# A change to a kernel

A Trainium2 kernel in raw Bass. Each change is traced through the code before it is run; then its result is given, and at the end why.

## The inputs

From the reference program:

~~~python
kernel_name = 'mk_prb_d2_jaxref_r8_a6f717'
~~~

The reference program's inputs, by name, type and shape:

~~~text
L0_attn_hidden_states: float32 [4, 512, 256]
L0_attn_Wq: float32 [256, 256]
L0_attn_Wk: float32 [256, 256]
L0_attn_Wv: float32 [256, 256]
L0_attn_Wo: float32 [256, 256]
L0_attn_gate: float32 [1, 16, 1, 1]
L0_ffn_gate_w: float32 [8, 256]
L0_ffn_gate_proj: float32 [8, 176, 256]
L0_ffn_up_proj: float32 [8, 176, 256]
L0_ffn_down_proj: float32 [8, 256, 176]
L1_attn_log_decay: float32 [16]
L1_attn_Wq: float32 [256, 256]
L1_attn_Wk: float32 [256, 256]
L1_attn_Wv: float32 [256, 256]
L1_attn_Wo: float32 [256, 256]
L1_attn_Wg1: float32 [256, 16]
L1_attn_Wg2: float32 [16, 256]
L1_attn_norm_w: float32 [256]
L1_ffn_w_router: float32 [256, 8]
L1_ffn_w_gate: float32 [8, 256, 512]
L1_ffn_w_up: float32 [8, 256, 512]
L1_ffn_w_down: float32 [8, 512, 256]
~~~

## The kernel

This version passes the check below. Parts that the changes do not touch are left out, as marked.

~~~python
from contextlib import ExitStack
import concourse.bass as bass
from concourse import mybir
F32 = mybir.dt.float32
F32R = mybir.dt.float32r
BF16 = mybir.dt.bfloat16
U32 = mybir.dt.uint32
I32 = mybir.dt.int32
ALU = mybir.AluOpType
ACT = mybir.ActivationFunctionType
AX_X = mybir.AxisListType.X
P = 128
BATCHES = 4
SEQ = 512
TOK = BATCHES * SEQ
TILES = SEQ // P
D = 256
KT = D // P
HEADS = 16
HD = D // HEADS
HG = 4
GROUPS = HEADS // HG
HH = HEADS // KT
EPS = 1e-5
E = 8
# ... lines 26 to 29 left out
BLOCKS = 2 * TOK // P + E - 1
# ... lines 31 to 36 left out
VW = 32
MW = HH * (HD + 1)
# ... lines 39 to 42 left out
def three(nc, out, pairs, last=True, start=True):
    n = len(pairs)
    for i, (ah, al, bh, bl) in enumerate(pairs):
        nc.tensor.matmul(out, ah, bh, start=start and i == 0, stop=False, skip_group_check=True)
        nc.tensor.matmul(out, ah, bl, start=False, stop=False, skip_group_check=True)
        mm = nc.tensor.matmul(out, al, bh, start=False, stop=last and i == n - 1, skip_group_check=True)
    return mm
# ... lines 50 to 58 left out
    def __init__(self, nc, sb, sem, slots=1):
# ... lines 60 to 65 left out
        self.vare_done, self.rstd_done, self.xn_done = sem("ln_vare"), sem("ln_rstd"), sem("ln_xn")
# ... lines 67 to 96 left out
class Routing:
    def __init__(self, nc, sb, sem, slots=1):
# ... lines 99 to 101 left out
        self.logits, self.top = sb("rt_logits", [P, n, E]), sb("rt_top", [P, n, E])
        self.idx, self.idxf = sb("rt_idx", [P, n, E], U32), sb("rt_idxf", [P, n, 2])
        self.gap, self.w1, self.w2 = sb("rt_gap", [P, n]), sb("rt_w1", [P, n]), sb("rt_w2", [P, n])
        self.copied, self.top_done, self.gap_done = sem("rt_copied"), sem("rt_top"), sem("rt_gap")
# ... lines 106 to 116 left out
    def choose_pair(self, dve, b, source, hot):
        nc, at = self.nc, self.at(b)
        nc.vector.tensor_copy(self.logits[:, at, :], source).then_inc(self.copied, 1)
        dve.wait_ge(self.iota_in, 16)
        dve.wait_ge(self.copied, b + 1)
        for t in range(at.start, at.stop):
            nc.vector.max(self.top[:, t, :], self.logits[:, t, :]).then_inc(self.top_done, 1)
        dve.wait_ge(self.top_done, 2 * TILES * b + TILES)
        nc.vector.tensor_tensor(self.gap[:, at], self.top[:, at, 1], self.top[:, at, 0], ALU.subtract).then_inc(self.gap_done, 1)
        for t in range(at.start, at.stop):
            nc.vector.max_index(self.idx[:, t, :], self.top[:, t, :], self.logits[:, t, :]).then_inc(self.top_done, 1)
        dve.wait_ge(self.top_done, 2 * TILES * (b + 1))
        nc.vector.tensor_copy(self.idxf[:, at, :], self.idx[:, at, 0:2]).then_inc(self.indexed, 1)
        dve.wait_ge(self.indexed, b + 1)
        for i in range(2):
            nc.vector.tensor_tensor(hot[i][:, bass.ds(b * TILES, TILES), :], self.iota8[:, :, :],
                                    self.idxf[:, at, i:i + 1].to_broadcast((P, TILES, E)), ALU.is_equal).then_inc(self.chosen, 1)
    def weigh_pair(self, dve, b, wts):
        nc, at = self.nc, self.at(b)
        dve.wait_ge(self.exp_done, b + 1)
        nc.vector.tensor_scalar(self.w1[:, at], self.gap[:, at], 1.0, None, ALU.add).then_inc(self.weighed, 1)
        dve.wait_ge(self.weighed, 3 * b + 1)
        nc.vector.reciprocal(self.w2[:, at], self.w1[:, at]).then_inc(self.weighed, 1)
        dve.wait_ge(self.weighed, 3 * b + 2)
        nc.vector.tensor_copy(wts[0][:, bass.ds(b * TILES, TILES)], self.w2[:, at])
        nc.vector.tensor_tensor(wts[1][:, bass.ds(b * TILES, TILES)], self.w2[:, at], self.gap[:, at],
                                ALU.mult).then_inc(self.weighed, 1)
class Dispatch:
    def __init__(self, nc, sb, sem, hot, ps, inrow, inblk=None, ids=None, posi=None):
        self.nc, self.hot, self.ps, self.inrow = nc, hot, ps, inrow
        B, T = BLOCKS + 1, TOK // P
        self.causal, self.after, self.before = sb("causal", [P, P]), sb("after", [P, P]), sb("before", [P, 1])
# ... lines 149 to 152 left out
        self.ends, self.base, self.place = sb("ends", [P, E]), sb("base", [P, E]), sb("place", [P, T, E])
# ... lines 154 to 171 left out
    def prepare(self, dve):
        nc, routed = self.nc, self.routed
        dve.wait_ge(self.tables_in, 48)
        nc.vector.tensor_copy(self.causalb[:, :], self.causal[:, :]).then_inc(self.cast, 1)
        nc.vector.tensor_copy(self.afterb[:, :], self.after[:, :]).then_inc(routed, 1)
        nc.vector.tensor_scalar(self.p1[:, :], self.before[:, :], -1.0, float(P), ALU.mult, ALU.add).then_inc(routed, 1)
        nc.vector.tensor_scalar(self.iota[:, :], self.after[:, 0:BLOCKS + 1], 1.0, None, ALU.subtract).then_inc(routed, 1)
        dve.wait_ge(routed, 3)
        nc.vector.tensor_scalar(self.pad[:, :], self.iota[:, :], float(P), self.p1[:, 0:1], ALU.mult, ALU.add).then_inc(routed, 1)
        nc.vector.tensor_scalar(self.over[:, :], self.after[:, 0:TOK // P], float(P), float(P), ALU.mult,
                                ALU.subtract).then_inc(routed, 1)
    def pick(self, dve):
        self.nc.vector.tensor_tensor(self.picks[:, :, :], self.hot[0][:, :, :], self.hot[1][:, :, :], ALU.add).then_inc(self.cast, 1)
# ... lines 185 to 195 left out
    def positions(self, dve):
        nc, routed, T, B = self.nc, self.routed, TOK // P, BLOCKS + 1
        dve.wait_ge(self.rank_ps, 1)
        nc.vector.tensor_copy(self.counts[:, :], self.ps[:, T * E:(T + 1) * E]).then_inc(routed, 1)
# ... lines 200 to 208 left out
        nc.vector.tensor_tensor(self.base[:, :], self.ends[:, :], self.nblk[:, :], ALU.subtract).then_inc(routed, 1)
        dve.wait_ge(routed, 10)
        nc.vector.tensor_scalar(self.base[:, :], self.base[:, :], float(P), 1.0, ALU.mult, ALU.subtract).then_inc(routed, 1)
# ... lines 212 to 235 left out
        for q in range(4):
            j = slice(q * PAIRS // 4, (q + 1) * PAIRS // 4)
# ... lines 238 to 246 left out
    def invert(self, pe):
        pe.wait_ge(self.rows_done, 2)
        for j in range(PAIRS):
            if j % (PAIRS // 4) == 0:
                pe.wait_ge(self.rows_done, 3 + j // (PAIRS // 4))
            mm = self.nc.tensor.matmul(self.ps[:, 0:2 * (BLOCKS + 1)], self.inrow[:, j, :], self.ids[:, j, :],
# ... lines 253 to 255 left out
    def tables(self, dve):
        nc, routed, B = self.nc, self.routed, BLOCKS + 1
        inv, slot_id, slot_pad, put, take = self.inv, self.slot_id, self.slot_pad, self.put, self.take
        dve.wait_ge(self.invert_ps, 1)
        nc.vector.tensor_copy(inv[:, :], self.ps[:, 0:2 * B]).then_inc(routed, 1)
# ... lines 261 to 266 left out
        nc.vector.tensor_tensor(slot_id[:, :], slot_id[:, :], inv[:, 0:B], ALU.add).then_inc(routed, 1)
        dve.wait_ge(routed, 28)
        nc.vector.scalar_tensor_tensor(put[:, :], slot_id[:, :], 1.0, slot_pad[:, :], ALU.subtract, ALU.add).then_inc(self.put_done, 1)
# ... lines 270 to 289 stand in the diff
        def sb(name, shape, dt=F32):
            return ctx.enter_context(nc.sbuf_tensor("a_" + name, shape, dt))
        def ps(name, shape):
            return ctx.enter_context(nc.psum_tensor("a_" + name, shape, F32))
        def sem(name):
            return stage_semaphore(nc, keep, "a_" + name)
        def sems(name, n):
            return [sem(f"{name}{i}") for i in range(n)]
        xacc, mem, pos0, wts0 = keep["xacc"], keep["mem"], keep["pos0"], keep["wts0"]
        ident, cos, sin = sb("ident", [P, P]), sb("cos", [P, SEQ]), sb("sin", [P, SEQ])
        headmask = sb("headmask", [P, MW])
        w = sb("w", [P, E, W0])
        MIX, DOWN = 0, KT * 2 * F0
        wqk = [sb(f"wqk{i}", [P, KT, 2 * D], F32R) for i in range(2)]
# ... lines 304 to 317 stand in the diff
        halves = spare.bitcast(BF16)
        nblk = PAIRS * (BLOCKS + 1)
        inblk = halves[:, 0:nblk].rearrange("p (j n) -> p j n", j=PAIRS)
        ids = halves[:, nblk:3 * nblk].rearrange("p (j n) -> p j n", j=PAIRS)
        inrow = partsall[:, :, :, :].rearrange("p i k n -> p (i k n)")[:, 0:PAIRS * P].rearrange("p (j n) -> p j n", n=P)
        xg = [sb(f"xg{i}", [P, D]) for i in range(XSLOTS)]
        xgT = [sb(f"xgT{i}", [P, KT, P]) for i in range(2)]
# ... lines 325 to 340 stand in the diff
        v_stored, qf_stored, parts_stored = (sem(n) for n in ("v_st", "qf_st", "parts_st"))
        gathered, y_stored = sems("gathered", XSLOTS), sems("y_st", YSLOTS)
# ... lines 343 to 356 stand in the diff
        @block.sync
        def _(sp):
            def load_x(b):
# ... lines 360 to 370 stand in the diff
                    for i in range(3):
                        sp.wait_ge(part_done[i], 2 * n + 2)
                        sp.dma_start(scratch["parts"][n, i].rearrange("k p n -> p k n"), parts[i]).then_inc(parts_stored, 16)
            def down(b, _):
                sp.wait_ge(y_done, b + 1)
                sp.dma_start(scratch["ys0"][b * P:(b + 1) * P, :], y[b % YSLOTS][:, :]).then_inc(y_stored[b % YSLOTS], 16)
# ... lines 377 to 379 left out
            for dst, src in ((rawqk[:, :, 0:D], "Wq0"), (rawqk[:, :, D:2 * D], "Wk0"),
                             (rawv[:, :, 0:D], "Wv0"), (rawv[:, :, D:D + E], "router0")):
                sp.dma_start(dst, io[src].rearrange("(k p) n -> p k n", p=P)).then_inc(raw_in, 16)
            routing.load(sp, io)
# ... lines 384 to 402 stand in the diff
            for done, n in ((v_stored, 1), (qf_stored, 1), (parts_stored, 3)):
                sp.wait_ge(done, 16 * n * BATCHES)
        @block.gpsimd
        def _(pool):
            def gather(b):
# ... lines 408 to 410 left out
                nc.gpsimd.indirect_dma_start(xg[s][:, :], None, scratch["xn0"].rearrange("b s d -> (b s) d"),
                                             bass.IndirectOffsetOnAxis(ap=dispatch.take[:, b:b + 1], axis=0)).then_inc(gathered[s], 16)
            def turn(b, _):
                if b + XSLOTS < BLOCKS:
                    gather(b + XSLOTS)
            def rest(n, i):
                pool.wait_ge(part_done[0], 2 * n + i + 1)
                pool.wait_ge(features, 2 * n + i + 1)
                nc.gpsimd.tensor_tensor(qk[n][:, half(i), :], qk[n][:, half(i), :], parts[0][:, half(i), :],
                                        ALU.subtract).then_inc(rest_done, 1)
            def third(n, i):
                pool.wait_ge(part_done[1], 2 * n + i + 1)
                pool.wait_ge(parts_stored, 48 * n)
# ... lines 424 to 437 stand in the diff
                if b == 0:
# ... lines 439 to 448 stand in the diff
            walk({"light": light, "turn": turn})
        @block.scalar
# ... lines 451 to 460 stand in the diff
                    act.wait_ge(set_done, SET)
                if b >= 2:
                    act.wait_ge(h_ps, b - 1)
                nc.scalar.activation(h[b % 2][:, 0:F0], psM[:, b % 2, 0:F0], ACT.Silu).then_inc(silu_done, 1)
            def turn_h(b, _):
# ... lines 466 to 468 left out
                nc.scalar.activation(hT[b % 2][:, :, :].rearrange("p k n -> p (k n)"), psXH[:, 1, 0:2 * P], ACT.Copy).then_inc(hT_done, 1)
            def down(b, _):
                act.wait_ge(y_ps, b + 1)
                if b >= YSLOTS:
# ... lines 473 to 482 stand in the diff
                nc.scalar.activation(feat[:, half(i), :], feat[:, half(i), :], ACT.Exp).then_inc(exp_done, 1)
            def first(n, i):
                act.wait_ge(rotated, 2 * n + i + 1)
                act.wait_ge(parts_stored, 48 * n)
                if n == 0:
                    act.wait_ge(dispatch.invert_ps, 1)
                nc.scalar.activation(parts[0][:, half(i), :], qk[n][:, half(i), :], ACT.Copy).then_inc(part_done[0], 1)
            def second(n, i):
                act.wait_ge(rest_done, 2 * n + i + 1)
# ... lines 492 to 524 stand in the diff
            def moments(b):
                dve.wait_ge(x_in[b], 16)
                norm.moments(dve, b, xacc)
            def normalise(b):
                if b >= 2:
                    dve.wait_ge(xn_stored[b % 2], 16 * (b // 2))
                    dve.wait_ge(xT_ps, b - 1)
                norm.apply(dve, b, xacc, xn[b % 2])
            def split_w(i, w, raw):
                dve.wait_ge(w_hi, i + 1)
# ... lines 535 to 545 stand in the diff
                nc.vector.tensor_tensor(h[b % 2][:, 0:F0], h[b % 2][:, 0:F0], psM[:, b % 2, F0:2 * F0], ALU.mult).then_inc(mult_done, 1)
            def turn(b, _):
# ... lines 548 to 550 left out
                nc.vector.tensor_copy(xgT[b % 2][:, :, :].rearrange("p k n -> p (k n)"), psXH[:, 0, 0:KT * P]).then_inc(xgT_done, 1)
            def sine(n, i):
                if n == 0 and i == 0:
                    dve.wait_ge(consts_in, CONSTS)
                dve.wait_ge(qk_copied, 2 * n + i + 1)
                dve.wait_ge(rotated, 2 * n + i)
                for h in range(KT):
                    last = nc.vector.tensor_tensor(crossed[:, h, :], qk[n][:, 2 * i + 1 - h, :], sin[:, :], ALU.mult)
                last.then_inc(sined, 1)
            def cosine(n, i):
                dve.wait_ge(sined, 2 * n + i + 1)
                nc.vector.tensor_tensor(qk[n][:, half(i), :], qk[n][:, half(i), :],
                                        cos[:, :].unsqueeze(1).to_broadcast((P, KT, SEQ)), ALU.mult).then_inc(cosined, 1)
            def rotate(n, i):
                dve.wait_ge(cosined, 2 * n + i + 1)
                nc.vector.tensor_tensor(qk[n][:, 2 * i, :], qk[n][:, 2 * i, :], crossed[:, 0, :], ALU.subtract)
                nc.vector.tensor_tensor(qk[n][:, 2 * i + 1, :], qk[n][:, 2 * i + 1, :], crossed[:, 1, :], ALU.add).then_inc(rotated, 1)
                dve.wait_ge(rotated, 2 * n + i + 1)
                if i:
                    dve.wait_ge(kfT_ps, n)
                else:
                    dve.wait_ge(qf_stored, 16 * n)
                if n == 0:
                    dve.wait_ge(dispatch.invert_ps, 1)
                nc.vector.tensor_scalar(feat[:, half(i), :], qk[n][:, half(i), :], 0.0, None, ALU.min).then_inc(min_done, 1)
            def feature(n, i):
                dve.wait_ge(exp_done, 2 * n + i + 1)
                nc.vector.scalar_tensor_tensor(feat[:, half(i), :], qk[n][:, half(i), :], 0.0, feat[:, half(i), :],
                                               ALU.max, ALU.add).then_inc(features, 1)
            def memory(n):
                dve.wait_ge(memory_ps, n + 1)
                for k in range(KT):
                    nc.vector.tensor_tensor(mem[:, n * KT + k, :], psT[:, 0, MW * k:MW * (k + 1)], headmask[:, :],
                                            ALU.mult).then_inc(memory_copied, 1)
            def light(n, s):
                if s == 0:
                    sine(n, 0)
                elif s == 1:
                    cosine(n, 0)
                elif s == 2:
# ... lines 591 to 629 stand in the diff
        @block.tensor
# ... lines 631 to 637 stand in the diff
            def turn_x(b):
                pe.wait_ge(norm.xn_done, TILES * (b + 1))
                free("x", b)
                for t in range(TILES):
# ... lines 642 to 661 stand in the diff
                    c = slice((KT * (i % 2) + m) * P, (KT * (i % 2) + m + 1) * P)
# ... lines 663 to 679 stand in the diff
                        at = t % 2 * D + k * P
                        mm = nc.tensor.transpose(psT[:, t // 2, at:at + P], feat[:, KT + k, t * P:(t + 1) * P], ident[:, :])
# ... lines 682 to 700 stand in the diff
                if b == 0:
                    pe.wait_ge(qk_copied, 2 * BATCHES)
# ... lines 703 to 706 left out
                for k in range(KT):
                    mm = nc.tensor.transpose(psXH[:, 0, k * P:(k + 1) * P], xg[s][:, k * P:(k + 1) * P], ident[:, :])
                mm.then_inc(x_ps, 1)
            def mix(b, _):
                owner[b] = pe.value_load(dispatch.expert[0:1, b:b + 1], min_val=0, max_val=E - 1)
# ... lines 712 to 714 left out
                for k in range(KT):
                    at = MIX + k * 2 * F0
                    mm = nc.tensor.matmul(psM[:, b % 2, 0:2 * F0], xgT[b % 2][:, k, :],
# ... lines 718 to 720 left out
            def turn_h(b, _):
# ... lines 722 to 724 left out
                for k in range(2):
                    mm = nc.tensor.transpose(psXH[:, 1, k * P:(k + 1) * P], h[b % 2][:, k * P:(k + 1) * P], ident[:, :])
                mm.then_inc(h_ps, 1)
            def down(b, _):
# ... lines 729 to 731 left out
                else:
                    pe.wait_ge(routing.copied, BATCHES)
                for k, rows in enumerate((P, F0 - P)):
                    at = DOWN + k * D
                    mm = nc.tensor.matmul(psY[:, 0:D], hT[b % 2][0:rows, k, :],
                                          w[0:rows, bass.ds(owner[b], 1), at:at + D].rearrange("p a n -> p (a n)"),
                                          start=k == 0, stop=k == 1)
# ... lines 739 to 753 stand in the diff
            for i in range(3, 2 * BATCHES):
                project_qk(i)
            dispatch.invert(pe)
            walk({"light": light, "turn": turn, "mix": mix, "turn_h": turn_h, "down": down})
RW = E + HD
PSLOTS = 2
def middle(nc, io, scratch, keep):
    with ExitStack() as ctx:
        def sb(name, shape, dt=F32):
            return ctx.enter_context(nc.sbuf_tensor("b_" + name, shape, dt))
        def sem(name):
            return stage_semaphore(nc, keep, "b_" + name)
        def sems(name, n):
            return [sem(f"{name}{i}") for i in range(n)]
        xacc, mem, hot, wts = keep["xacc"], keep["mem"], keep["hot"], keep["wts"]
        decay, cdec = keep["decay"], keep["cdec"]
        pos0, wts0 = keep["pos0"], keep["wts0"]
# ... lines 771 to 773 left out
        vst = [sb(f"vst{g}", [P, TILES, HG * VW]) for g in range(GROUPS)]
# ... lines 775 to 779 left out
        norm, routing = Norm(nc, sb, sem), Routing(nc, sb, sem)
        sel = sb("sel", [P, HG * (HD + 1)])
        gates = sb("gates", [P, 2, HEADS])
        after, before = sb("after", [P, P]), sb("before", [P, 1])
        rel, causal = sb("rel", [P, P]), sb("causal", [P, P])
        ldrows, ldall = sb("ldrows", [P, KT]), sb("ldall", [P, HEADS])
        qdec, kdec = sb("qdec", [P, KT, P]), sb("kdec", [P, HEADS])
# ... lines 787 to 789 left out
        wqk = [sb(f"wqk{i}", [P, KT, 2 * D], F32R) for i in range(2)]
# ... lines 791 to 795 left out
        xn = combined
        combT = sb("combT", [P, KT, SEQ])
        kk = combT[:, :, :].rearrange("p k (t n) -> p (k t) n", n=D)
        xT = [sb(f"xT{i}", [P, KT, SEQ], F32R) for i in range(2)]
        half = sb("half", [P, KT, SEQ])
        parts = [sb(f"part{i}", [P, KT, SEQ], BF16) for i in range(3)]
        v32 = sb("v32", [P, TILES, HEADS, VW])
# ... lines 803 to 807 left out
        psM = ctx.enter_context(nc.psum_tensor("b_psM", [P, 2, SEQ], F32))
        psV = ctx.enter_context(nc.psum_tensor("b_psV", [P, SEQ], F32))
        psN = ctx.enter_context(nc.psum_tensor("b_psN", [P, SEQ], BF16))
        psX = ctx.enter_context(nc.psum_tensor("b_psX", [P, 2, SEQ], F32))
# ... lines 812 to 818 left out
        consts_in, weights_in, w_hi, w_lo, tables, masked, g_done, omg_done, padded = (
            sem(n) for n in ("consts_in", "weights_in", "w_hi", "w_lo", "tables", "masked", "g_done", "omg_done", "padded"))
        qf_in, heads_ps, recips, scaled, terms, combined_done = (
            sem(n) for n in ("qf_in", "heads_ps", "recips", "scaled", "terms", "combined"))
        combT_ps, combT_done, y_ps, residual_done, xT_ps, xhi, xlo = (
            sem(n) for n in ("combT_ps", "combT_done", "y_ps", "residual", "xT_ps", "xhi", "xlo"))
        xn_stored = keep["xn_stored"]
# ... lines 826 to 828 left out
        part_stored, stored = keep["part_stored"], keep["stored"]
        low_ps, low_done, lowT_ps, lowT_done, gate_ps, gate_done, kk_ps, kk_done, v_ps, v_done = (
            sem(n) for n in ("low_ps", "low", "lowT_ps", "lowT", "gate_ps", "gate", "kk_ps", "kk", "v_ps", "v"))
# ... lines 832 to 838 left out
        def loop(eng, attend, steps, ready=lambda: None):
# ... lines 840 to 856 left out
        def _(sp):
# ... lines 858 to 910 left out
            def store_xn(n):
                sp.wait_ge(norm.xn_done, TILES * n + TILES)
                sp.dma_start(scratch["xn1"][n].rearrange("(t p) d -> p t d", p=P), xn[:, :, :]).then_inc(xn_stored, 16)
# ... lines 914 to 931 left out
        def _(pool):
# ... lines 933 to 935 left out
            def combine(t):
                def step(n):
# ... lines 938 to 964 left out
            def rest(i):
                def step(n):
# ... lines 967 to 990 left out
        def _(act):
# ... lines 992 to 1007 left out
            def copy_xT(n):
                act.wait_ge(xT_ps, n + 1)
                nc.scalar.activation(xT[0][:, :, :], psX[:, :, :], ACT.Copy).then_inc(xhi, 1)
            def silu_half(i):
                def step(n):
# ... lines 1013 to 1053 left out
        def _(dve):
# ... lines 1055 to 1085 left out
            def weigh_terms(t):
                def step(n):
# ... lines 1088 to 1116 left out
            def fold_next(t):
                def step(n):
# ... lines 1119 to 1130 left out
            def normalise(n):
                norm.apply(dve, n, xacc, xn)
            def split_xT(n):
                dve.wait_ge(xhi, n + 1)
                nc.vector.tensor_tensor(xT[1][:, :, :], psX[:, :, :], xT[0][:, :, :].bitcast(F32), ALU.subtract).then_inc(xlo, 1)
# ... lines 1136 to 1185 left out
        def _(pe):
# ... lines 1187 to 1233 left out
            def heads(t):
                def step(n):
# ... lines 1236 to 1246 left out
                    ps = second(n) if t % 2 else psX
# ... lines 1248 to 1270 left out
            def turn_x(n):
                pe.wait_ge(norm.xn_done, TILES * n + TILES)
                for t in range(TILES):
                    for k in range(KT):
                        mm = nc.tensor.transpose(psX[:, k, t * P:(t + 1) * P], xn[:, t, k * P:(k + 1) * P], ident[:, :])
                mm.then_inc(xT_ps, 1)
            def project_half(i):
                def step(n):
# ... lines 1279 to 1313 left out
            def project_tokens(i, free, done):
                def step(n):
                    ps = second(n) if i else psX
# ... lines 1317 to 1346 left out
CHUNKS = BATCHES * NC
UPDATES = NC - 1
LSTEPS = 12
NORMALISE, TURN, PROJECT = LSTEPS - 3, LSTEPS - 2, LSTEPS - 1
WCOLS = KT * H1 * 2 + HT1 * D
def main_order():
    steps = [(n, s) for n in range(CHUNKS) for s in range(LSTEPS)]
    first, tail = LSTEPS, LSTEPS + LSTEPS // 2
    order = [("rank", 0, 0)]
# ... lines 1356 to 1360 left out
    slots, used, given = BLOCKS * 5, 0, 0
    for b in range(BLOCKS):
        for kind, n in (("gate", b + 1), ("turn_h", b), ("up", b + 1), ("down", b), ("turn", b + 3)):
# ... lines 1364 to 1375 left out
def layer1_main(nc, io, scratch, keep, out):
    with ExitStack() as ctx:
        def sb(name, shape, dt=F32):
            return ctx.enter_context(nc.sbuf_tensor("d_" + name, shape, dt))
        def ps(name, shape):
            return ctx.enter_context(nc.psum_tensor("d_" + name, shape, F32))
        def sem(name):
            return stage_semaphore(nc, keep, "d_" + name)
        def sems(name, n):
            return [sem(f"{name}{i}") for i in range(n)]
        xacc, hot, wts = keep["xacc"], keep["hot"], keep["wts"]
# ... lines 1387 to 1390 left out
        xT = [sb(f"xT{i}", [P, KT, P]) for i in range(2)]
# ... lines 1392 to 1406 left out
        psG, psU, psH, psY, psX, psR = (ps(n, [P, SEQ]) for n in ("psG", "psU", "psH", "psY", "psX", "psR"))
        ps0, ps1 = (ps(f"ps{i}", [P, SEQ]) for i in range(2))
        dispatch = Dispatch(nc, sb, sem, hot, psR, inrow)
# ... lines 1410 to 1420 left out
        back_in, half_added, added, stored = sems("back_in", BATCHES), sem("half_added"), sem("added"), sem("stored")
        CONSTS = 16 * 5
        CHUNK_IN = 16 * (2 * len(Q_PARTS) + 4)
        order = main_order()
# ... lines 1425 to 1489 left out
        def _(pool):
# ... lines 1491 to 1503 left out
            def light(n, s):
# ... lines 1505 to 1517 left out
        def _(act):
# ... lines 1519 to 1533 left out
            def light(n, s):
# ... lines 1535 to 1545 left out
        def _(dve):
# ... lines 1547 to 1571 left out
            def gate_out(n):
# ... lines 1573 to 1575 left out
                if 0 < c < NC - 1:
                    dve.wait_ge(update_done, updates_before(n) + 1)
                    dve.wait_ge(state_done, states_before(n))
                    for k in range(KT):
                        last = nc.vector.scalar_tensor_tensor(state[:, k, :], state[:, k, :], cdec[:, k:k + 1], update[:, k, :],
# ... lines 1581 to 1588 left out
            def normalise(n):
                dve.wait_ge(rs_done, n + 1)
                nc.vector.tensor_tensor(o[:, :].rearrange("p (h d) -> p h d", d=HD), o[:, :].rearrange("p (h d) -> p h d", d=HD),
                                        rs[:, :].unsqueeze(2).to_broadcast((P, HEADS, HD)), ALU.mult).then_inc(scaled, 1)
                dve.wait_ge(scaled, n + 1)
                dve.wait_ge(normT_ps, n)
                nc.vector.tensor_tensor(normed[:, :], o[:, :], normw[:, :], ALU.mult).then_inc(normed_done, 1)
# ... lines 1596 to 1598 left out
            def light(n, s):
# ... lines 1600 to 1609 left out
            def combine(b, _):
                dve.wait_ge(back_in[b], 32)
                dve.wait_ge(o_done, TILES * (b + 1))
                for i in range(2):
                    if i:
                        dve.wait_ge(half_added, b + 1)
                    for t in range(TILES):
                        n = b * TILES + t
                        last = nc.vector.scalar_tensor_tensor(xacc[:, n, :], w[:, b, (i * TILES + t) * D:(i * TILES + t + 1) * D],
# ... lines 1619 to 1624 left out
        def _(pe):
# ... lines 1626 to 1731 left out
            def light(n, s):
# ... lines 1733 to 1746 left out
def two_layers(nc, io, out):
    with ExitStack() as ctx:
        def sb(name, shape, dt=F32):
            return ctx.enter_context(nc.sbuf_tensor(name, shape, dt))
        def dram(name, shape, dt=F32):
            return nc.dram_tensor("scratch_" + name, shape, dt, kind="Internal").ap()
        scratch = {
# ... lines 1754 to 1768 left out
        with ExitStack() as inner:
            keep["mem"] = inner.enter_context(nc.sbuf_tensor("mem", [P, BATCHES * KT, MW], F32))
            keep["pos0"] = inner.enter_context(nc.sbuf_tensor("pos0", [P, PAIRS], I32))
            keep["wts0"] = [inner.enter_context(nc.sbuf_tensor(f"wts0{i}", [P, TOK // P], F32)) for i in range(2)]
            layer0_front(nc, io, scratch, keep)
            end_stage(nc, keep)
            keep["hot"] = [inner.enter_context(nc.sbuf_tensor(f"hot{i}", [P, TOK // P, E], F32)) for i in range(2)]
            keep["wts"] = [inner.enter_context(nc.sbuf_tensor(f"wts{i}", [P, TOK // P], F32)) for i in range(2)]
            keep["stored"], keep["part_stored"], keep["xn_stored"] = (
                nc.alloc_semaphore(n) for n in ("stored", "part_stored", "xn_stored"))
            keep["decay"] = inner.enter_context(nc.sbuf_tensor("decay", [P, HEADS, CH], F32))
            keep["cdec"] = inner.enter_context(nc.sbuf_tensor("cdec", [P, KT], F32))
# ... lines 1781 to 1801 left out
    c['after'] = np.tile((p + 1).astype(np.float32), (128, 1))
# ... lines 1803 to 1837 left out
~~~

## The check

Each version is built for the chip and then run in the instruction-level simulator with its race detector on. The run must end, and the outputs must be finite and agree with the reference within bounds. A version can fail by a data race, a semaphore race, a deadlock, NaN or inf, wrong values, a read of memory that it has not written, or a refusal by the build. The simulator fills memory that was never written with NaN and refuses most reads of bytes that still belong to an earlier tile.

## Change 1, to the kernel above

~~~diff
--- before.py
+++ after.py
@@ -270,20 +270,16 @@
         dve.wait_ge(self.put_done, 1)
         nc.vector.tensor_scalar(take[:, :], put[:, :], TOK - 1, None, ALU.bitwise_and).then_inc(self.take_done, 1)
 W0 = KT * 2 * F0 + 2 * D
-FSTEPS = 11
-PAIRS_OF_BANKS = 3
+FSTEPS = 14
+FOFFSET = 8
+XT_SLOTS = 3
 def front_order():
-    steps = [(n, s) for n in range(BATCHES) for s in range(FSTEPS)]
     order = [("turn", 0, 0), ("turn", 1, 0), ("mix", 0, 0), ("turn", 2, 0)]
-    given, lead = 0, 4
     for b in range(BLOCKS + 1):
         for kind, n in (("mix", b + 1), ("down", b - 1), ("turn_h", b), ("turn", b + 3)):
             if 0 <= n < BLOCKS:
                 order.append((kind, n, 0))
-        while given < len(steps) and given < len(steps) * (b + 1) // (BLOCKS - lead):
-            order.append(("light", *steps[given]))
-            given += 1
-    order += [("light", *step) for step in steps[given:]]
+        order += [("light", n, b - FOFFSET * n) for n in range(BATCHES) if 0 <= b - FOFFSET * n < FSTEPS]
     return order
 def layer0_front(nc, io, scratch, keep):
     with ExitStack() as ctx:
@@ -304,14 +300,17 @@
         wv = [sb(f"wv{i}", [P, KT, D + E], F32R) for i in range(2)]
         norm, routing = Norm(nc, sb, sem, BATCHES), Routing(nc, sb, sem, BATCHES)
         hot = [sb(f"hot{i}", [P, TOK // P, E]) for i in range(2)]
-        xn = [sb(f"xn{i}", [P, TILES, D]) for i in range(2)]
-        kf = xn
-        xT = [[sb(f"xT{b}{i}", [P, KT, SEQ], F32R) for i in range(2)] for b in range(BATCHES)]
+        xnall = sb("xn", [P, 2, TILES, D])
+        xn = [xnall[:, i, :, :] for i in range(2)]
+        xTall = [sb(f"xT{i}", [P, 2, KT, SEQ], F32R) for i in range(XT_SLOTS)]
+        xT = [[xTall[b % XT_SLOTS][:, i, :, :] for i in range(2)] for b in range(BATCHES)]
+        v = [sb(f"v{b}", [P, TILES, D]) for b in range(BATCHES)]
+        kf = v
         qk = [sb(f"qk{b}", [P, 2 * KT, SEQ]) for b in range(BATCHES)]
         crossed, feat = sb("crossed", [P, KT, SEQ]), sb("feat", [P, 2 * KT, SEQ])
         partsall = sb("parts", [P, 3, 2 * KT, SEQ], BF16)
         parts = [partsall[:, i, :, :] for i in range(3)]
-        v32 = sb("v32", [P, TILES, HEADS, VW])
+        v32 = xnall[:, :, :, :].rearrange("p i t d -> p (i t d)").rearrange("p (t h w) -> p t h w", t=TILES, w=VW)
         spare = feat[:, :, :].rearrange("p k n -> p (k n)")
         rawqk = spare[:, 0:KT * 2 * D].rearrange("p (k n) -> p k n", k=KT)
         rawv = spare[:, KT * 2 * D:KT * 2 * D + KT * (D + E)].rearrange("p (k n) -> p k n", k=KT)
@@ -325,16 +324,15 @@
         h = [sb(f"h{i}", [P, 2 * P]) for i in range(2)]
         hT = [sb(f"hT{i}", [P, 2, P]) for i in range(2)]
         y = [sb(f"y{i}", [P, D]) for i in range(YSLOTS)]
-        banks = [ps(f"ps{i}", [P, 2, SEQ]) for i in range(PAIRS_OF_BANKS)]
-        psT, psM, psXH = banks
-        psR, psY = ps("psR", [P, SEQ]), ps("psY", [P, SEQ])
+        psT, psXH, psV = ps("psT", [P, 2, SEQ]), ps("psXH", [P, 2, SEQ]), ps("psV", [P, TILES, SEQ])
+        psM, psR, psY = psV[:, 0:2, :], psV[:, 2, :], psV[:, 3, :]
         dispatch = Dispatch(nc, sb, sem, hot, psR, inrow, inblk, ids, pos0)
         ident_in, x_in, consts_in, w_in = sem("ident_in"), sems("x_in", BATCHES), sem("consts_in"), sem("w_in")
-        raw_in, w_hi, w_lo = sem("raw_in"), sem("w_hi"), sem("w_lo")
+        raw_in, w_hi, w_lo, qk_lo = sem("raw_in"), sem("w_hi"), sem("w_lo"), sem("qk_lo")
         xn_stored = sems("xn_st", 2)
-        xT_ps, xhi, xlo, logits_ps = (sem(n) for n in ("xT_ps", "xhi", "xlo", "logits_ps"))
-        qk_ps, qk_copied, v_ps, v_copied, kfT_ps, kf_copied, memory_ps, memory_copied = (
-            sem(n) for n in ("qk_ps", "qk_copied", "v_ps", "v_copied", "kfT_ps", "kf_copied", "memory_ps", "memory_copied"))
+        xT_ps, xhi, xlo, vl_ps, v_done = (sem(n) for n in ("xT_ps", "xhi", "xlo", "vl_ps", "v_done"))
+        qk_ps, qk_copied, v_copied, kfT_ps, kf_copied, memory_ps, memory_copied = (
+            sem(n) for n in ("qk_ps", "qk_copied", "v_copied", "kfT_ps", "kf_copied", "memory_ps", "memory_copied"))
         sined, cosined, rotated, min_done, exp_done, features = (
             sem(n) for n in ("sined", "cosined", "rotated", "min", "exp", "features"))
         part_done, rest_done, set_done = sems("part", 3), sem("rest"), sem("set")
@@ -343,14 +341,15 @@
         x_ps, xgT_done, mix_ps, silu_done, mult_done, h_ps, hT_done, y_ps, y_done = (
             sem(n) for n in ("x_ps", "xgT", "mix_ps", "silu", "mult", "h_ps", "hT", "y_ps", "y"))
         RAW, CONSTS, WEIGHTS, SET = 16 * 4, 16 * 3, 16 * 6, 4
-        users = [("x", 0), ("x", 1), ("qk", 0), ("x", 2), ("qk", 1), ("x", 3)] + [("qk", i) for i in range(2, 2 * BATCHES)]
+        users = [("x", 0), ("x", 1), ("x", 2), ("qk", 0), ("x", 3), ("qk", 1)] + [("qk", i) for i in range(2, 2 * BATCHES)]
+        banks = [(psT, psXH)[i % 2] for i in range(len(users))]
         order = front_order()
         def walk(parts):
             for kind, n, s in order:
                 if kind in parts:
                     parts[kind](n, s)
         def bank(kind, n):
-            return banks[users.index((kind, n)) % PAIRS_OF_BANKS]
+            return banks[users.index((kind, n))]
         def half(i):
             return slice(KT * i, KT * (i + 1))
         block = ctx.enter_context(nc.Block())
@@ -360,11 +359,11 @@
                 sp.dma_start(xacc[:, b * TILES:(b + 1) * TILES, :],
                              io["x"][b].rearrange("(t p) d -> p t d", p=P)).then_inc(x_in[b], 16)
             def light(n, s):
-                if s == 1:
+                if s == 6:
                     sp.wait_ge(v_copied, n + 1)
                     sp.dma_start(scratch["v"][n].rearrange("(t p) n -> p t n", p=P),
                                  v32[:, :, :, :].rearrange("p t h w -> p t (h w)")).then_inc(v_stored, 16)
-                elif s == 7:
+                elif s == 8:
                     sp.wait_ge(features, 2 * n + 1)
                     sp.dma_start(scratch["qf"][n].rearrange("k p n -> p k n"), feat[:, 0:KT, :]).then_inc(qf_stored, 16)
                 elif s == FSTEPS - 1:
@@ -384,19 +383,22 @@
             load_x(2)
             load_x(3)
             dispatch.load(sp, io)
+            def store_xn(b):
+                sp.wait_ge(norm.xn_done, TILES * (b + 1))
+                sp.dma_start(scratch["xn0"][b].rearrange("(t p) d -> p t d", p=P), xn[b % 2]).then_inc(xn_stored[b % 2], 16)
+            store_xn(0)
+            store_xn(1)
             for k in range(KT):
                 for i, name in enumerate(("gate0", "up0")):
                     at = MIX + (2 * k + i) * F0
                     sp.dma_start(w[:, :, at:at + F0], io[name][k * P:(k + 1) * P, :].rearrange("p (e f) -> p e f", f=F0)).then_inc(w_in, 16)
+                store_xn(2 + k)
             for k, rows in enumerate((P, F0 - P)):
                 at = DOWN + k * D
                 sp.dma_start(w[0:rows, :, at:at + D],
                              io["down0"].rearrange("(e f) n -> f e n", f=F0)[k * P:k * P + rows, :, :]).then_inc(w_in, 16)
             for dst, src in ((cos, "cos"), (sin, "sin"), (headmask, "headmask")):
                 sp.dma_start(dst[:, :], io[src]).then_inc(consts_in, 16)
-            for b in range(BATCHES):
-                sp.wait_ge(norm.xn_done, TILES * (b + 1))
-                sp.dma_start(scratch["xn0"][b].rearrange("(t p) d -> p t d", p=P), xn[b % 2][:, :, :]).then_inc(xn_stored[b % 2], 16)
             walk({"light": light, "down": down})
             for s in range(YSLOTS):
                 sp.wait_ge(y_stored[s], 16 * ((BLOCKS - 1 - s) // YSLOTS + 1))
@@ -424,14 +426,17 @@
                 nc.gpsimd.tensor_tensor(parts[2][:, half(i), :], qk[n][:, half(i), :], parts[1][:, half(i), :],
                                         ALU.subtract).then_inc(part_done[2], 1)
             def light(n, s):
-                if s == 6:
+                if s == 9:
                     rest(n, 0)
-                elif s == 7:
+                elif s == 10:
                     rest(n, 1)
-                elif s == 8:
+                elif s == 11:
                     third(n, 0)
-                elif s == 9:
+                elif s == 12:
                     third(n, 1)
+            def split_w(i, w, raw):
+                pool.wait_ge(w_hi, i + 1)
+                nc.gpsimd.tensor_tensor(w[1][:, :, :], raw, w[0][:, :, :].bitcast(F32), ALU.subtract).then_inc(qk_lo, 1)
             norm.setup(pool)
             for b in range(BATCHES):
                 norm.power(pool, b)
@@ -439,10 +444,14 @@
                     dispatch.setup()
                     for i in range(2):
                         nc.gpsimd.memset(h[i][:, F0:2 * P], 0.0).then_inc(set_done, 1)
+                if b == 1:
+                    pool.wait_ge(norm.rstd_done, 2)
+                    split_w(1, wqk, rawqk)
+            for stored in xn_stored:
+                pool.wait_ge(stored, 16 * BATCHES // 2)
+            pool.wait_ge(xT_ps, BATCHES)
             nc.gpsimd.memset(v32[:, :, :, HD:HD + 1], 1.0).then_inc(set_done, 1)
             nc.gpsimd.memset(v32[:, :, :, HD + 1:VW], 0.0).then_inc(set_done, 1)
-            for stored in xn_stored:
-                pool.wait_ge(stored, 16 * BATCHES // 2)
             pool.wait_ge(dispatch.take_done, 1)
             for b in range(XSLOTS):
                 gather(b)
@@ -451,10 +460,15 @@
         def _(act):
             def copy_xT(b):
                 act.wait_ge(xT_ps, b + 1)
-                nc.scalar.activation(xT[b][0][:, :, :], bank("x", b)[:, :, :], ACT.Copy).then_inc(xhi, 1)
+                if b >= XT_SLOTS:
+                    act.wait_ge(qk_ps, 2 * (b - XT_SLOTS) + 2)
+                nc.scalar.activation(xT[b][0], bank("x", b)[:, :, :], ACT.Copy).then_inc(xhi, 1)
             def copy_qk(i):
                 act.wait_ge(qk_ps, i + 1)
                 nc.scalar.activation(qk[i // 2][:, half(i % 2), :], bank("qk", i)[:, :, :], ACT.Copy).then_inc(qk_copied, 1)
+            def take_v(b):
+                act.wait_ge(vl_ps, b + 1)
+                nc.scalar.activation(v[b][:, :, :], psV[:, :, 0:D], ACT.Copy).then_inc(v_done, 1)
             def mix(b, _):
                 act.wait_ge(mix_ps, b + 1)
                 if b == 0:
@@ -473,10 +487,12 @@
                     act.wait_ge(y_stored[b % YSLOTS], 16 * (b // YSLOTS))
                 nc.scalar.activation(y[b % YSLOTS][:, :], psY[:, 0:D], ACT.Copy).then_inc(y_done, 1)
             def copy_v(n):
-                act.wait_ge(v_ps, n + 1)
+                act.wait_ge(v_done, n + 1)
                 act.wait_ge(v_stored, 16 * n)
                 act.wait_ge(memory_ps, n)
-                nc.scalar.activation(v32[:, :, :, 0:HD], psT[:, :, :].rearrange("p a (t h d) -> p (a t) h d", t=2, d=HD),
+                for stored in xn_stored:
+                    act.wait_ge(stored, 16 * BATCHES // 2)
+                nc.scalar.activation(v32[:, :, :, 0:HD], v[n][:, :, :].rearrange("p t (h d) -> p t h d", d=HD),
                                      ACT.Copy).then_inc(v_copied, 1)
             def exp(n, i):
                 act.wait_ge(min_done, 2 * n + i + 1)
@@ -492,33 +508,40 @@
                 nc.scalar.activation(parts[1][:, half(i), :], qk[n][:, half(i), :], ACT.Copy).then_inc(part_done[1], 1)
             def copy_kf(n):
                 act.wait_ge(kfT_ps, n + 1)
-                act.wait_ge(xn_stored[n % 2], 16 * BATCHES // 2)
-                nc.scalar.activation(kf[n % 2][:, :, :], psT[:, :, :].rearrange("p a (t n) -> p (a t) n", n=D),
+                act.wait_ge(v_copied, n + 1)
+                nc.scalar.activation(kf[n][:, :, :], psT[:, :, :].rearrange("p a (t n) -> p (a t) n", n=D),
                                      ACT.Copy).then_inc(kf_copied, 1)
             def light(n, s):
-                if s == 0:
+                if s == 5:
                     copy_v(n)
-                elif s == 2:
+                elif s == 6:
                     routing.exp(act, n)
                     exp(n, 0)
-                elif s == 5:
                     exp(n, 1)
-                elif s == 6:
+                elif s == 8:
                     first(n, 0)
-                elif s == 7:
+                elif s == 9:
                     first(n, 1)
+                elif s == 10:
+                    copy_kf(n)
                     second(n, 0)
-                elif s == 8:
-                    copy_kf(n)
+                elif s == 11:
                     second(n, 1)
             act.wait_ge(raw_in, RAW)
             for dst, src in ((wv, rawv), (wqk, rawqk)):
                 nc.scalar.activation(dst[0][:, :, :], src, ACT.Copy).then_inc(w_hi, 1)
-            for kind, n in users:
-                if kind == "x":
-                    copy_xT(n)
-                else:
-                    copy_qk(n)
+            copy_xT(0)
+            copy_xT(1)
+            take_v(0)
+            copy_xT(2)
+            take_v(1)
+            copy_qk(0)
+            copy_xT(3)
+            take_v(2)
+            copy_qk(1)
+            take_v(3)
+            for i in range(2, 2 * BATCHES):
+                copy_qk(i)
             walk({"light": light, "mix": mix, "turn_h": turn_h, "down": down})
         @block.vector
         def _(dve):
@@ -535,11 +558,12 @@
                 nc.vector.tensor_tensor(w[1][:, :, :], raw, w[0][:, :, :].bitcast(F32), ALU.subtract).then_inc(w_lo, 1)
             def split_xT(b):
                 dve.wait_ge(xhi, b + 1)
-                nc.vector.tensor_tensor(xT[b][1][:, :, :], bank("x", b)[:, :, :], xT[b][0][:, :, :].bitcast(F32),
+                nc.vector.tensor_tensor(xT[b][1], bank("x", b)[:, :, :], xT[b][0].bitcast(F32),
                                         ALU.subtract).then_inc(xlo, 1)
             def choose(b):
-                dve.wait_ge(logits_ps, b + 1)
-                routing.choose_pair(dve, b, (psY if b % 2 else psR)[:, 0:TILES * E].rearrange("p (t e) -> p t e", e=E), hot)
+                dve.wait_ge(vl_ps, b + 1)
+                dve.wait_ge(v_done, b + 1)
+                routing.choose_pair(dve, b, psV[:, :, D:D + E], hot)
             def mix(b, _):
                 dve.wait_ge(mix_ps, b + 1)
                 dve.wait_ge(silu_done, b + 1)
@@ -591,39 +615,39 @@
                     rotate(n, 0)
                 elif s == 3:
                     sine(n, 1)
-                    routing.weigh_pair(dve, n, wts0)
                 elif s == 4:
                     cosine(n, 1)
                 elif s == 5:
                     rotate(n, 1)
-                elif s == 6:
+                elif s == 7:
                     feature(n, 0)
-                elif s == 7:
+                    routing.weigh_pair(dve, n, wts0)
+                elif s == 8:
                     feature(n, 1)
-                elif s == FSTEPS - 1:
+                elif s == 12:
                     memory(n)
             moments(0)
             moments(1)
             split_w(0, wv, rawv)
             normalise(0)
-            split_w(1, wqk, rawqk)
+            normalise(1)
+            split_xT(0)
             moments(2)
-            split_xT(0)
-            normalise(1)
+            split_xT(1)
             moments(3)
-            split_xT(1)
             choose(0)
             normalise(2)
-            dispatch.prepare(dve)
             split_xT(2)
             choose(1)
             normalise(3)
+            split_xT(3)
             choose(2)
-            split_xT(3)
+            dispatch.prepare(dve)
             choose(3)
             dve.wait_ge(routing.chosen, 2 * BATCHES)
             dispatch.pick(dve)
-            dve.wait_ge(w_lo, 2)
+            dve.wait_ge(qk_lo, 1)
+            dve.wait_ge(w_lo, 1)
             dispatch.positions(dve)
             dispatch.tables(dve)
             walk({"light": light, "turn": turn, "mix": mix})
@@ -631,7 +655,7 @@
         def _(pe):
             owner = {}
             def free(kind, n):
-                k = users.index((kind, n)) - PAIRS_OF_BANKS
+                k = users.index((kind, n)) - 2
                 if k >= 0:
                     kind, n = users[k]
                     pe.wait_ge(xlo if kind == "x" else qk_copied, n + 1)
@@ -642,20 +666,20 @@
                     for k in range(KT):
                         mm = nc.tensor.transpose(bank("x", b)[:, k, t * P:(t + 1) * P], xn[b % 2][:, t, k * P:(k + 1) * P], ident[:, :])
                 mm.then_inc(xT_ps, 1)
-            def logits(b):
+            def project_v(b):
                 pe.wait_ge(xlo, b + 1)
                 pe.wait_ge(w_lo, 1)
-                if b >= 2:
-                    pe.wait_ge(routing.copied, b - 1)
+                if b:
+                    pe.wait_ge(routing.copied, b)
+                    pe.wait_ge(v_done, b)
                 for t in range(TILES):
                     c = slice(t * P, (t + 1) * P)
-                    mm = three(nc, (psY if b % 2 else psR)[:, t * E:(t + 1) * E],
-                               [(xT[b][0][:, k, c], xT[b][1][:, k, c], wv[0][:, k, D:D + E], wv[1][:, k, D:D + E])
-                                for k in range(KT)])
-                mm.then_inc(logits_ps, 1)
+                    mm = three(nc, psV[:, t, 0:D + E], [(xT[b][0][:, k, c], xT[b][1][:, k, c], wv[0][:, k, :], wv[1][:, k, :])
+                                                        for k in range(KT)])
+                mm.then_inc(vl_ps, 1)
             def project_qk(i):
                 b = i // 2
-                pe.wait_ge(w_lo, 2)
+                pe.wait_ge(qk_lo, 1)
                 pe.wait_ge(xlo, b + 1)
                 free("qk", i)
                 for m in range(KT):
@@ -663,17 +687,10 @@
                     mm = three(nc, bank("qk", i)[:, m, :], [(wqk[0][:, k, c], wqk[1][:, k, c], xT[b][0][:, k, :], xT[b][1][:, k, :])
                                                             for k in range(KT)])
                 mm.then_inc(qk_ps, 1)
-            def project_v(n):
+            def turn_kf(n):
                 if n == 0:
                     pe.wait_ge(qk_copied, 2 * BATCHES)
                 pe.wait_ge(memory_copied, KT * n)
-                for t in range(TILES):
-                    c = slice(t * P, (t + 1) * P)
-                    mm = three(nc, psT[:, t // 2, t % 2 * D:(t % 2 + 1) * D],
-                               [(xT[n][0][:, k, c], xT[n][1][:, k, c], wv[0][:, k, 0:D], wv[1][:, k, 0:D]) for k in range(KT)])
-                mm.then_inc(v_ps, 1)
-            def turn_kf(n):
-                pe.wait_ge(v_copied, n + 1)
                 pe.wait_ge(features, 2 * n + 2)
                 for t in range(TILES):
                     for k in range(KT):
@@ -682,19 +699,18 @@
                 mm.then_inc(kfT_ps, 1)
             def memorise(n):
                 pe.wait_ge(kf_copied, n + 1)
+                pe.wait_ge(v_copied, n + 1)
                 pe.wait_ge(set_done, SET)
                 for k in range(KT):
                     for t in range(TILES):
-                        mm = nc.tensor.matmul(psT[:, 0, MW * k:MW * (k + 1)], kf[n % 2][:, t, k * P:(k + 1) * P],
+                        mm = nc.tensor.matmul(psT[:, 0, MW * k:MW * (k + 1)], kf[n][:, t, k * P:(k + 1) * P],
                                               v32[:, t, HH * k:HH * (k + 1), 0:HD + 1], start=t == 0, stop=t == TILES - 1,
                                               skip_group_check=True)
                 mm.then_inc(memory_ps, 1)
             def light(n, s):
-                if s == 0:
-                    project_v(n)
-                elif s == 8:
+                if s == 9:
                     turn_kf(n)
-                elif s == 9:
+                elif s == 11:
                     memorise(n)
             def turn(b, _):
                 s = b % XSLOTS
@@ -739,15 +755,15 @@
                 mm.then_inc(y_ps, 1)
             pe.wait_ge(ident_in, 16)
             turn_x(0)
-            logits(0)
             turn_x(1)
-            logits(1)
+            project_v(0)
+            turn_x(2)
+            project_v(1)
             project_qk(0)
-            turn_x(2)
-            logits(2)
+            turn_x(3)
+            project_v(2)
             project_qk(1)
-            turn_x(3)
-            logits(3)
+            project_v(3)
             project_qk(2)
             pe.wait_ge(routing.copied, BATCHES)
             dispatch.rank(pe)
~~~

### Trace

1. Hunks in diff order.
 - `front_order`: `FSTEPS` 14, `FOFFSET` 8; light step s of batch n sits at b = 8n + s.
 - Buffers: `xnall` holds both `xn` slots and is the storage of `v32`; three `xT` slots; four `v` tiles, `kf = v`.
 - PSUM: `psT`, `psXH` two banks each, `psV` four; `psM`, `psR`, `psY` are views of `psV`. Semaphores `qk_lo`, `vl_ps`, `v_done` come; `logits_ps`, `v_ps` go. `users` and `banks` change.
 - SP: step numbers; `store_xn` moves ahead of and among the weight loads.
 - Pool: steps, the wqk low half, later `v32` memsets.
 - ACT: `take_v`, `copy_v` from `v`, explicit prologue order.
 - DVE: new prologue, `choose` from `psV`, `weigh_pair` at step 7.
 - PE: `project_v` covers v and logits together, `turn_kf` and `memorise` move.

2. Space. Removed: eight xT tiles of 2·512·4 = 4096 B (32768), `v32` 8192, two `xn` of 4096 (8192): 49152 B. Added: three xT of 8192 (24576), `xnall` 8192, four `v` of 4096 (16384): 49152 B. Net zero. PSUM: 4 + 4 + 8 KiB = 16 KiB, all eight banks, as before. The `v32` view has 2·4·256 = 2048 elements = 4·16·32, so it fits.

3. `three(nc, psV[:, t, 0:D + E], ...)` writes 264 fp32 columns, under 512, one bank per t. The Trainium skill's PSUM page says `first_mm` clears the whole bank's bits on the written quadrants; each t has its own bank and its group finishes before the next, so no group clears another.

4. Do ACT and DVE read the same `psV` bank together? `take_v(b)` waits `vl_ps` b+1 and increments `v_done`. `choose(b)` waits `v_done` b+1 before the copy of `psV[:, :, D:D + E]`, shape [128,4,8], matching `logits[:, at, :]`. PE overwrites only after `routing.copied` b and `v_done` b. After batch 3, PE waits `routing.copied, BATCHES`, which follows `v_done` 4, before `rank` writes bank 2; mix and down come later in the same queue. Closed.

5. Bank rotation: x0 psT, x1 psXH, x2 psT, qk0 psXH, x3 psT, qk1 psXH, qk2 psT, ..., qk7 psXH. `free` looks two back: x2 waits xlo 1, qk0 xlo 2, x3 xlo 3, qk1 qk_copied 1, qk2 xlo 4, qk3 qk_copied 2. `split_xT` waits `xhi`, so `xlo` covers both readers. `turn` 0 and `turn_kf(0)` wait for `qk_copied` 8.

6. Does the third-slot reuse deadlock? `xT[3]` takes slot 0. `copy_xT(3)` waits `qk_ps` 2, meaning qk0, qk1 and the earlier `project_v(0)` are done. Project_qk(1) stands behind turn_x(3) and project_v(2) on PE.
 - turn_x(3): xn_done 16 and xlo 3, from normalise(3) and split_xT(2), both ahead of split_xT(3) on DVE.
 - project_v(2): copied 2 and v_done 2, from choose(1) and take_v(1), both ahead of the blocked points.
 - project_qk(1): qk_copied 1, from copy_qk(0), ahead of copy_xT(3) on ACT.
 
 So `qk_ps` reaches 2, copy_xT(3) goes, then split_xT(3), choose(2) and project_v(3). No cycle.

7. First trips of that prologue. DVE normalise(0), normalise(1), split_xT(0), split_xT(1), choose(0). ACT copies x0 and x1, then take_v(0). PE turns x0 and x1 before project_v(0); it needs xn_done 8, available before choose(0). Turn_x(2) needs normalise(2), after choose(0), which needs only project_v(0). Closed.

8. `store_xn(0)` and `(1)` wait xn_done 4 and 8; normalise(2) waits `xn_stored[0]` 16 and xT_ps 1, normalise(3) `xn_stored[1]` 16 and xT_ps 2. `store_xn(2)` can be issued only after normalise(2), hence after the first store landed, so two stores never share a count in flight. The weight DMAs between them hold nothing that DVE needs for normalising.

9. Pool `split_w(1, wqk, rawqk)`: all operands SBUF, legal for GpSimd. `w_hi` 2 follows ACT's `raw_in` wait and its write of wqk[0]. The printed part of `Norm` does not show where `rstd_done` rises; power(0) and power(1) stand before the wait of 2, and moments(0), (1) come first on DVE, which needs nothing from this split by then. The raw bytes lie in `feat`, where `inblk` and `ids` also live: DVE waits `qk_lo` 1 and `w_lo` 1 before `positions`. PE waits `qk_lo` before wqk and `w_lo` before wv.

10. `v32` over `xn`: who still uses xn? Stores and transposes. Pool waits both `xn_stored` at 32 and `xT_ps` 4 before the memsets. ACT `copy_v` waits both stores and has passed xT_ps 4 in `copy_xT(3)`. SP's v store also reads the padding columns, though it waits only `v_copied`; ACT's mix(0) waits `set_done, SET` and precedes light(0,5), so `v_copied` carries the memsets.

11. Reuse of the single `v32`: `copy_v(n)` waits `v_stored` 16n and `memory_ps` n. For n=1 it is at b=13; the store is at b=6 and memorise(0) at b=11. `memorise` waits `v_copied` n+1 and `kf_copied` n+1. `copy_kf(n)` overwrites v[n] after `v_copied` n+1, so its reader is complete.

12. Light chain, n=0: rotate at b=2 and 5, exps at 6, features at 7 and 8, first at 8 and 9, rest at 9 and 10, second at 10 and 11, third at 11 and 12, parts store at 13; turn_kf 9, copy_kf 10, memorise 11, memory 12. Each wait points to an earlier b. Does n=1, starting at b=8, trample shared tiles? rotate(1,0) at b=10 waits `qf_stored` 16 (store at 8); rotate(1,1) at 13 waits `kfT_ps` 1 (b=9); first(1,0) at 16 waits `parts_stored` 48 (b=13); turn_kf(1) at 17 waits `memory_copied` 2 (b=12). Crossed is guarded by `rotated`. For n=3 the last step is b=37, within range(40) with BLOCKS 39, so all 14 steps are emitted.

13. `weigh_pair` at step 7 waits `exp_done` n+1, raised by `routing.exp` at step 6. `prepare` comes after choose(2); its `routed` order is unchanged and `positions` still follows it.

14. Weighing. The riskiest new access is `copy_xT(3)` over slot 0; `act.wait_ge(qk_ps, 2 * (b - XT_SLOTS) + 2)` closes it, with step 6 excluding a cycle. The `v32` overlay is second and closes through the two Pool waits and ACT's own. No fault remains in the printed lines; left are unseen `Norm` counts and one net extra semaphore. The forecast is a pass.

Verdict before the run: it passes the check (chance of passing: 86 in 100).

### Result

The version passed the check. It also gave the right result on a Trainium2 chip.

## Why change 1 passed

A near version was refused by the build:

~~~text
AssertionError: ran out of SBUF while allocating tensor a_place (dt.float32[128, 16, 8]); need 512B, have 480B (base=228864, top=229344)
  line 1785, in two_layers: layer0_front(nc, io, scratch, keep)
  line 328, in layer0_front: dispatch = Dispatch(nc, sb, sem, hot, psR, inrow, inblk, ids, pos0)
  line 153, in __init__: self.ends, self.base, self.place = sb("ends", [P, E]), sb("base", [P, E]), sb("place", [P, T, E])
  line 287, in sb: return ctx.enter_context(nc.sbuf_tensor("a_" + name, shape, dt))
~~~

From that version to this one (the hunks that bear on the fault; 2 others are left out):

~~~diff
--- before.py
+++ after.py
@@ -301,14 +301,15 @@
         norm, routing = Norm(nc, sb, sem, BATCHES), Routing(nc, sb, sem, BATCHES)
         hot = [sb(f"hot{i}", [P, TOK // P, E]) for i in range(2)]
-        xn = [sb(f"xn{i}", [P, TILES, D]) for i in range(2)]
-        kf = xn
+        xnall = sb("xn", [P, 2, TILES, D])
+        xn = [xnall[:, i, :, :] for i in range(2)]
         xTall = [sb(f"xT{i}", [P, 2, KT, SEQ], F32R) for i in range(XT_SLOTS)]
         xT = [[xTall[b % XT_SLOTS][:, i, :, :] for i in range(2)] for b in range(BATCHES)]
         v = [sb(f"v{b}", [P, TILES, D]) for b in range(BATCHES)]
+        kf = v
         qk = [sb(f"qk{b}", [P, 2 * KT, SEQ]) for b in range(BATCHES)]
         crossed, feat = sb("crossed", [P, KT, SEQ]), sb("feat", [P, 2 * KT, SEQ])
         partsall = sb("parts", [P, 3, 2 * KT, SEQ], BF16)
         parts = [partsall[:, i, :, :] for i in range(3)]
-        v32 = sb("v32", [P, TILES, HEADS, VW])
+        v32 = xnall[:, :, :, :].rearrange("p i t d -> p (i t d)").rearrange("p (t h w) -> p t h w", t=TILES, w=VW)
         spare = feat[:, :, :].rearrange("p k n -> p (k n)")
         rawqk = spare[:, 0:KT * 2 * D].rearrange("p (k n) -> p k n", k=KT)
@@ -447,8 +448,9 @@
                     pool.wait_ge(norm.rstd_done, 2)
                     split_w(1, wqk, rawqk)
+            for stored in xn_stored:
+                pool.wait_ge(stored, 16 * BATCHES // 2)
+            pool.wait_ge(xT_ps, BATCHES)
             nc.gpsimd.memset(v32[:, :, :, HD:HD + 1], 1.0).then_inc(set_done, 1)
             nc.gpsimd.memset(v32[:, :, :, HD + 1:VW], 0.0).then_inc(set_done, 1)
-            for stored in xn_stored:
-                pool.wait_ge(stored, 16 * BATCHES // 2)
             pool.wait_ge(dispatch.take_done, 1)
             for b in range(XSLOTS):
@@ -489,4 +491,6 @@
                 act.wait_ge(v_stored, 16 * n)
                 act.wait_ge(memory_ps, n)
+                for stored in xn_stored:
+                    act.wait_ge(stored, 16 * BATCHES // 2)
                 nc.scalar.activation(v32[:, :, :, 0:HD], v[n][:, :, :].rearrange("p t (h d) -> p t h d", d=HD),
                                      ACT.Copy).then_inc(v_copied, 1)
@@ -505,6 +509,6 @@
             def copy_kf(n):
                 act.wait_ge(kfT_ps, n + 1)
-                act.wait_ge(xn_stored[n % 2], 16 * BATCHES // 2)
-                nc.scalar.activation(kf[n % 2][:, :, :], psT[:, :, :].rearrange("p a (t n) -> p (a t) n", n=D),
+                act.wait_ge(v_copied, n + 1)
+                nc.scalar.activation(kf[n][:, :, :], psT[:, :, :].rearrange("p a (t n) -> p (a t) n", n=D),
                                      ACT.Copy).then_inc(kf_copied, 1)
             def light(n, s):
~~~

The easiest break was space. The replaced `xn`, `v32` and eight `xT` tiles took 8192 + 8192 + 32768 = 49152 B per partition. This version takes 8192 for `xnall`, 24576 for `xTall` and 16384 for `v`: 49152 again. The near version held a separate `v32` as well, 57344 B. Its message fits: `a_place` needed 512 B and 480 were left, so it was 32 B short there; `v32` as a view of `xnall` returns 8192. The limit is the message's `top=229344`, an end address 32 B under the 224 KiB (229376 B) that the Trainium skill's SBUF page gives as active per partition; where that page's 16 KiB of DMA scratch lies in this build is not printed.

The overlay then needs order, which comes from the code. Pool waits `xn_stored` and `pool.wait_ge(xT_ps, BATCHES)` before its `v32` memsets, so stores and transposes of `xn` are over; `copy_v` waits for both stores, and ACT passed `xT_ps` 4 in `copy_xT(3)`. With `v32` in those bytes `kf` cannot stay there: `kf = v`, and `act.wait_ge(v_copied, n + 1)` keeps `copy_kf` from overwriting `v[n]` before `copy_v` has read it. The kernel without these waits is not run.

The trace in hindsight. The forecast was right. Step 2 decided it: its net zero is the sum that the near version missed by 8192 B; steps 10 and 11 closed the overlay. Step 7 is false in "which needs only project_v(0)": `choose(0)` also waits `v_done` 1 from `take_v(0)`, and `iota_in` 16. Step 12 is false in "Each wait points to an earlier b": inside `rotate`, `dve.wait_ge(rotated, 2 * n + i + 1)` is met in the same step. Neither changes the outcome. Step 9 rested on left-out `Norm` lines for `rstd_done`; the pass settles for this version that this wait is met, and that the extra semaphore fits.

To carry over. When a change adds tiles to a nearly full SBUF and pays by laying one tile over another, add up both sets in bytes, then check that every reader of the old tile is waited for before the first write under the new name, and that any other alias of the old bytes has moved or is kept apart by waits.
